# A change to a kernel

A Trainium2 kernel in raw Bass. Each change is traced through the code before it is run; then its result is given, and at the end why.

## The inputs

From the reference program:

~~~python
kernel_name = 'mk_conv_preact_d4_conv_nhwc128_r2_ac10bd'
~~~

The reference program's inputs, by name, type and shape:

~~~text
x: float32 [1, 192, 192, 64]
L0_conv_norm_w: float32 [64]
L0_conv_norm_b: float32 [64]
L0_conv_left_w: float32 [64, 64]
L0_conv_left_b: float32 [64]
L0_conv_right_w: float32 [64, 64]
L0_conv_right_b: float32 [64]
L0_conv_lgate_w: float32 [64, 64]
L0_conv_lgate_b: float32 [64]
L0_conv_rgate_w: float32 [64, 64]
L0_conv_rgate_b: float32 [64]
L0_conv_ogate_w: float32 [64, 64]
L0_conv_ogate_b: float32 [64]
L0_conv_ton_w: float32 [64]
L0_conv_ton_b: float32 [64]
L0_conv_out_w: float32 [64, 64]
L0_conv_out_b: float32 [64]
L1_conv_ln1_g: float32 [64]
L1_conv_ln1_b: float32 [64]
L1_conv_W_proj: float32 [64, 256]
L1_conv_W_gate: float32 [64, 64]
L1_conv_ln2_g: float32 [64]
L1_conv_ln2_b: float32 [64]
L1_conv_W_ab: float32 [64, 64]
L2_conv_ln_w: float32 [64]
L2_conv_ln_b: float32 [64]
L2_conv_w1: float32 [512, 64]
L2_conv_w2: float32 [64, 256]
L3_conv_mask: float32 [1, 192, 192]
L3_conv_norm_g: float32 [64]
L3_conv_norm_b: float32 [64]
L3_conv_norm_out_g: float32 [64]
L3_conv_norm_out_b: float32 [64]
L3_conv_Wa: float32 [64, 64]
L3_conv_ba: float32 [64]
L3_conv_Wb: float32 [64, 64]
L3_conv_bb: float32 [64]
L3_conv_Wga: float32 [64, 64]
L3_conv_bga: float32 [64]
L3_conv_Wgb: float32 [64, 64]
L3_conv_bgb: float32 [64]
L3_conv_Wo: float32 [64, 64]
L3_conv_bo: float32 [64]
L3_conv_Wgo: float32 [64, 64]
L3_conv_bgo: float32 [64]
~~~

## The kernel

This version passes the check below. Parts that the changes do not touch are left out, as marked.

~~~python
from contextlib import ExitStack
import numpy as np
import concourse.bass as bass
from concourse import mybir
F32 = mybir.dt.float32
BF16 = mybir.dt.bfloat16
ALU = mybir.AluOpType
ACT = mybir.ActivationFunctionType
AX = mybir.AxisListType
P = 128
N = 192
C = 64
U = 8
ROW = U * C
TILES = N * N // (P * U)
TILES_A = N // U
COLS = TILES * U
GROUPS = C // 2
QUARTERS = 4
GPQ = GROUPS // QUARTERS
GN_COUNT = float(N * N * 2)
GN_EPS = 1e-5
LN_EPS = 1e-5
ROOT_C = 8.0
PAIRS = U // 2
HALF = U // 2
VALUES = 2 * C
GATES = 3 * C
PROJ = 5 * C
FOLD = PROJ + 2 * C
BIAS_ROWS = 32
BLK = 8
BLOCKS = C // BLK
B_SLOTS = 4
CHANNEL_PAIRS = BLK // 2
HID = 256
FP8_MAX = 448.0
SPLIT = float(2 ** 20)
SUBNORMAL = 1.5 * 2.0 ** 14
TRIANGLES = {0: 0, 1: 1, 3: 2}
LAST = 3
FIRST = 2
RING = 4
NORM_RING = 6
PARTS = {0: (9, 9, 9, 6, 3), 1: (9, 9, 9, 6, 3), 2: (9, 9, 9, 6, 3)}
# ... lines 46 to 52 stand in the diff
    first, start, end = t0 - max(leads), t0 + 2 - min(leads), t0 + n - min(leads)
    turns = 0
    def step(i, buffer, which):
        for lead, f, *ring in stages:
            if which(lead):
                t, m = i(lead), buffer + lead
                f(t, m % 2, m % RING) if ring else f(t, m % 2)
    def peeled(i):
        step(lambda lead: i + lead, i, lambda lead: t0 <= i + lead < t0 + n)
    for i in range(first, start):
        peeled(i)
    if turns:
        with eng.Fori(start, start + turn * (turns - 1) + 1, turn) as i:
            for j in range(turn):
                step(lambda lead: i + (j + lead), start + j, lambda lead: True)
    for i in range(start + turn * turns, end):
        peeled(i)
def wait_free(eng, semaphore, value):
    if not (isinstance(value, int) and value <= 0):
        eng.wait_ge(semaphore, value)
def build(nc, x_in, weights, biases, norms, mask, mlp_norm, w1, w2, out, layers=4):
    with ExitStack() as ctx:
        def sb(name, shape, dt=F32):
            return ctx.enter_context(nc.sbuf_tensor(name, shape, dt))
        def sem(name):
            return ctx.enter_context(nc.semaphore(name))
        x_nat = nc.dram_tensor("x_nat", (N, N, C), F32, kind="Internal").ap()
        x_mid = [nc.dram_tensor(f"x_mid{i}", (TILES, P, ROW), F32, kind="Internal").ap() for i in range(2)]
        gate_dram = nc.dram_tensor("gate_dram", (3 * TILES, P, ROW), F32, kind="Internal").ap()
        pairs = sb("pairs", [P, 2, C, COLS])
        work = sb("work", [P, 11264])
        def part(buf, lo, n, bufs=2):
            return buf[:, lo:lo + n * bufs].rearrange("p (b f) -> p b f", b=bufs)
        xin, normed = part(work, 0, ROW), part(work, 1024, ROW, NORM_RING)
# ... lines 87 to 92 left out
        xres, gate = part(work, 0, ROW, RING), part(work, 8192, ROW, RING)
        xn_out, xnT_out = part(work, 2048, ROW, RING), part(work, 4096, ROW)
# ... lines 95 to 103 left out
        hidden = part(wide, 0, U * HID, RING)
# ... lines 105 to 110 left out
        x_chan = part(work, 1024, ROW, RING)
# ... lines 112 to 132 left out
        stats = sb("stats", [P, RING, PAIRS, 6])
        ln_s = sb("ln_s", [P, RING, 3, U])
# ... lines 135 to 141 left out
        amax_scale = sb("amax_scale", [P, RING, U])
# ... lines 143 to 146 left out
        gn_rstd = sb("gn_rstd", [P, C])
# ... lines 148 to 156 left out
        (s_const,
# ... lines 158 to 161 left out
         x_centred,
         x_scaled,
# ... lines 164 to 166 left out
         rstd_ready,
         xn_ready,
# ... lines 169 to 177 left out
         z_act, z_dve,
         res_loaded,
         out_ready,
         prod_ready,
         xnew_ready,
         xnew_stored,
         shift_ready,
         sq_ready,
         sums_ready,
                  gn_step, gn_deviation, gn_ready, tables,
         anchor_ready,
         h_weights, gn_doubled, column_spread, column_ready,
         x_turned, x_chan_ready, centred_ready, h_moments_ready, h_var_ready, sigma_ready, sigma_turned, sigma_row_ready,
         g_ready, h_step, h_squared,
         hs_ready, habs_ready, hadd_ready, hq_ready,
         qT_ready, sx2_ready,
         acc_ready, relu_ready, acc_used,
         hid_step, hid_scaled, hid_abs, hid_added, hid_q,
         hqT_ready,
         mlp_out_ready, mres_loaded, least_ready, sg_ready,
         wq_cleared, wq_loaded,
         in_moments, in_step, in_summed,
         s_apart) = [sem(f"sem_{k}") for k in range(80)]
        x_loaded, gate_stored, xnew_stored, mres_loaded, qT_ready, hqT_ready = [
            (one, sem(f"sem_odd_{k}")) for k, one in enumerate((x_loaded, gate_stored, xnew_stored, mres_loaded, qT_ready, hqT_ready))]
        b_staged = [sem(f"sem_b_rows_{k}") for k in range(B_SLOTS)]
        res_loaded = [res_loaded] + [sem(f"sem_res_{k}") for k in range(1, RING)]
        x_whole = [sem(f"sem_whole_{k}") for k in range(len(WHOLE))]
        tri_before = {l: sum(k in TRIANGLES for k in range(l)) for l in range(5)}
        def x_base(l):
            return TILES * l
        def input_base(l):
# ... lines 210 to 215 stand in the diff
            return (n - b) * (each // 2) + each
        def tile_landed(dmas, l, t, b, ring=2):
            each = 16 * dmas[l]
            return (t - b) * (each // ring) + (each + all_landed(dmas, l, ring))
        def all_landed(dmas, l, ring=2):
            return TILES // ring * 16 * sum(dmas[:l])
        def tokens(ap):
            return ap.rearrange("p (u c) -> p u c", c=C)
        def over_tokens(ap):
            return ap.unsqueeze(1).to_broadcast([P, U, C])
        def over_channels(ap):
            return ap.unsqueeze(2).to_broadcast([P, U, C])
        def whole_tile(t):
            return x_all[:, bass.ds(t, 1), :].rearrange("p o f -> p (o f)")
        def cols(t):
            return bass.ds(t * U, U)
        def load_b_rows(eng, k, odd):
            for h in range(2):
                for side in range(2):
                    eng.dma_start(b_rows[64 * odd:64 * odd + 64, k % B_SLOTS, side, :, 96 * h:96 * h + 96],
                                  pairs[64 * h:64 * h + 64, side, k * BLK + odd:(k + 1) * BLK:2, N:COLS])\
                        .then_inc(b_staged[k % B_SLOTS], 16)
        block = ctx.enter_context(nc.Block())
        @block.sync
        def _(sp):
            def load_natural(dst, t, free0, signal):
                sp.dma_start(tokens(dst)[0:64], free0[0]).then_inc(signal, 16)
                sp.dma_start(tokens(dst)[64:P], free0[1]).then_inc(signal, 16)
            def lane_rows(t, part_b):
                if part_b:
                    f = (t - TILES_A) * U
                    return [x_nat[bass.ds(f + h * (N // 2), U), P:N, :].rearrange("f l c -> l f c") for h in range(2)]
# ... lines 248 to 253 left out
            def rows_of(buffer, pieces):
                size = P // len(pieces)
                return [(tokens(buffer[size * h:size * h + size]), piece) for h, piece in enumerate(pieces)]
            def x_source(l, t, part_b):
                if l == 0:
                    return [tokens(x_in[t])]
                if l == 1:
                    return lane_rows(t, part_b)
                return [tokens(x_mid[l - 2][t])]
            def x_target(l, t, part_b):
                if l == LAST:
                    return [tokens(out[t])]
                if l == 0:
                    return lane_first_rows(t, part_b)
                return [tokens(x_mid[l - 1][t])]
# ... lines 269 to 281 left out
            def load_x(l, t, b, part_b):
                if l in TRIANGLES:
                    wait_free(sp, x_centred, input_base(l) + t - 1)
                else:
                    wait_free(sp, x_turned, t - 1)
                for dst, src in rows_of(xin[:, b, :], x_source(l, t, part_b)):
                    sp.dma_start(dst, src).then_inc(x_loaded[b], 16)
            def load_residual(l, q, t, r, part_b):
                wait_free(sp, xnew_ready, x_base(l) + t - 3)
                for dst, src in rows_of(xres[:, r, :], x_source(l, t, part_b)):
                    sp.dma_start(dst, src).then_inc(res_loaded[r], 16)
                sp.dma_start(gate[:, r, :], gate_dram[TILES * q + t]).then_inc(res_loaded[r], 16)
            def load_residual_mlp(l, t, b):
                wait_free(sp, xnew_ready, x_base(l) + t - 1)
                for dst, src in rows_of(xres_m[:, b, :], x_source(l, t, False)):
                    sp.dma_start(dst, src).then_inc(mres_loaded[b], 16)
# ... lines 298 to 304 left out
            def store_x(l, t, b, part_b):
                sp.wait_ge(xnew_ready, x_base(l) + t + 1)
                for src, dst in rows_of(new_tile(l, t), x_target(l, t, part_b)):
                    sp.dma_start(dst, src).then_inc(xnew_stored[b], 16)
            for l in range(layers):
# ... lines 310 to 312 left out
                if l in TRIANGLES:
# ... lines 314 to 324 left out
                        load_b_rows(sp, k, 0)
                    sp.wait_ge(chan_done, CHANNEL_PAIRS * BLOCKS * (q + 1))
                    if l == 1:
                        sp.wait_ge(s_quant, 9)
                    for b in range(2):
                        sp.wait_ge(gate_stored[b], 8 * TILES * (q + 1))
                    pipeline(sp, [(3, lambda t, b, r: load_residual(l, q, t, r, in_part_b(l, t)), RING),
                                  (0, lambda t, b: store_x(l, t, b, in_part_b(l, t)))])
                else:
                    pipeline(sp, [(6, lambda t, b: load_x(l, t, b, False)),
                                  (-1, transpose_q)])
                    pipeline(sp, [(-5, lambda t, b: load_residual_mlp(l, t, b)),
                                  (-6, lambda t, b: store_x(l, t, b, False)),
                                  (-3, transpose_hidden)])
            for b in range(2):
                sp.wait_ge(xnew_stored[b], all_landed(X_STORES, layers))
                sp.wait_ge(gate_stored[b], 8 * TILES * tri_before[layers])
        @block.gpsimd
        def _(pool):
            pool.memset(ident[:], 0.0).then_inc(s_const, 1)
            pool.memset(ones[:], 1.0).then_inc(s_const, 1)
            pool.memset(half_power[:], -0.5).then_inc(s_const, 1)
            pool.memset(root_power[:], 0.5).then_inc(s_const, 1)
            pool.memset(table_probe[:], 1.0).then_inc(s_const, 1)
            pool.wait_ge(s_const, 5)
            pool.affine_select(out=ident[:], in_=ident[:], compare_op=ALU.not_equal, fill=1.0, base=0,
                               pattern=[[-1, P]], channel_multiplier=1).then_inc(s_const, 1)
            def shift(src, r, b):
                wait_free(pool, sums_ready, r - 1)
                pool.tensor_tensor(tokens(shifted[:, b, :]), tokens(src), over_tokens(anchor[:]), ALU.subtract)\
                    .then_inc(shift_ready, 1)
            def centre(l, t, b):
# ... lines 357 to 379 stand in the diff
            def update_mlp(l, t, b):
                pool.wait_ge(prod_ready, x_base(l) + t + 1)
                wait_free(pool, xnew_stored[b], tile_landed(X_STORES, l, t - 2, b))
                pool.tensor_tensor(xnew[:, b, :], prod_m[:, b, :], xres_m[:, b, :], ALU.add).then_inc(xnew_ready, 1)
            def shift_new(l, t, b):
                pool.wait_ge(xnew_ready, x_base(l) + t + 1)
                if t == 0:
                    pool.wait_ge(anchor_ready, 1)
                shift(xnew[:, b, :], t, b)
            def mlp_weights():
                pool.wait_ge(out_ready, 2 * TILES)
                pool.memset(work[:, 3072:3072 + 2 * P], 0.0).then_inc(h_weights, 1)
                pool.tensor_tensor(tokens(w_bias), over_tokens(mlp_wb[:, 1, :]), over_channels(ident[:, 0:U]), ALU.mult)                    .then_inc(h_weights, 1)
                pool.memset(w_centre, 0.0).then_inc(h_weights, 1)
                for e in range(2):
                    rows = slice(C * e, C * e + C)
                    pool.wait_ge(h_weights, 3 + e)
                    pool.tensor_scalar(w_centre[rows, rows], ident[rows, rows], 1.0 / C, None, ALU.subtract).then_inc(h_weights, 1)
                pool.wait_ge(h_weights, 5)
                pool.tensor_tensor(w_centre_scale.rearrange("p (e c) -> p e c", e=2), w_centre.rearrange("p (e c) -> p e c", e=2),
                                   mlp_wb[:, 0, :].unsqueeze(1).to_broadcast([P, 2, C]), ALU.mult).then_inc(h_weights, 1)
            def h_sigma(t, b):
                pool.wait_ge(h_var_ready, t + 1)
                wait_free(pool, sigma_turned, t - 1)
                wait_free(pool, h_step, 4 * (t - 2) + 2)
                pool.tensor_tensor(sigma[:, b, 0:U], var_all[:, t, :], root_power[:], ALU.pow).then_inc(sigma_ready, 1)
            def hidden_full_scale(t, b, r):
                pool.wait_ge(hid_step, 3 * t + 2)
                pool.tensor_tensor(sg_all[:, t, :], amax_scale[:, r, :], sx2_all[:, t, :], ALU.mult).then_inc(sg_ready, 1)
            for l in range(layers):
                if l not in TRIANGLES:
                    mlp_weights()
# ... lines 412 to 421 left out
                else:
                    pipeline(pool, [(2, h_sigma)])
                    pipeline(pool, [(-2, hidden_full_scale, RING),
# ... lines 425 to 427 left out
        def _(dve):
# ... lines 429 to 456 left out
            def split_weights():
                dve.wait_ge(s_quant_pe, 1)
                n = 9
                for bank, dst, width in ((2, w1s, 2 * HID), (3, w2s, 2 * C)):
                    rest = w_rest[:, 0:width]
                    n += 5
                    chain(dve.tensor_copy(dst[:, 0, :], ps[:, bank, 0:width]), n - 4)
                    chain(dve.tensor_tensor(rest, ps[:, bank, 0:width], dst[:, 0, :], ALU.subtract), n - 3)
                    chain(dve.tensor_copy(dst[:, 1, :], rest), n - 2)
                    chain(dve.tensor_tensor(rest, rest, dst[:, 1, :], ALU.subtract), n - 1)
                    chain(dve.tensor_copy(dst[:, 2, :], rest), n)
# ... lines 468 to 488 left out
            def moments_of_new(l, k, g):
                lo = sum(PARTS[l + 1][:k])
# ... lines 491 to 510 left out
            def sums_of_parts(n):
# ... lines 512 to 515 left out
                dve.wait_ge(in_moments, sum(len(PARTS[k]) for k in range(n + 1)))
# ... lines 517 to 548 left out
            def group_norm(l):
                base = 9 * l
                def step(ins, k):
                    ins.then_inc(gn_step, 1)
                    dve.wait_ge(gn_step, base + k)
                if l < 3:
                    dve.wait_ge(in_summed, 2 * (l + 1))
                    dve.tensor_scalar(gn_s[:, 5, :], ps[:, 1, 0:GROUPS], 1.0 / GN_COUNT, GN_EPS, ALU.mult, ALU.add).then_inc(gn_step, 5)
                    dve.wait_ge(gn_step, base + 5)
                else:
                    dve.wait_ge(sums_ready, TILES)
                    dve.tensor_reduce(gn_s[:, 0, :], ps[:, SUM, :].rearrange("p (u g e) -> p g u e", u=U, e=2), AX.XY, ALU.add)
                    step(dve.tensor_reduce(gn_s[:, 1, :], ps[:, SQ, :].rearrange("p (u g e) -> p g u e", u=U, e=2), AX.XY, ALU.add), 1)
                    step(dve.tensor_scalar(gn_s[:, 2, :], gn_s[:, 0, :], 1.0 / GN_COUNT, None, ALU.mult), 2)
                    step(dve.tensor_tensor(gn_s[:, 3, :], gn_s[:, 2, :], gn_s[:, 2, :], ALU.mult), 3)
                    step(dve.scalar_tensor_tensor(out=gn_s[:, 4, :], in0=gn_s[:, 1, :], scalar=1.0 / GN_COUNT, in1=gn_s[:, 3, :],
                                                  op0=ALU.mult, op1=ALU.subtract), 4)
                    step(dve.tensor_scalar(gn_s[:, 5, :], gn_s[:, 4, :], 0.0, GN_EPS, ALU.max, ALU.add), 5)
                mean = gn_s[:, 2, :].unsqueeze(2).to_broadcast([P, GROUPS, 2])
                if l < 3:
                    step(dve.tensor_copy(gn_mean[:].rearrange("p (g e) -> p g e", e=2), mean), 6)
                else:
                    step(dve.tensor_tensor(gn_mean[:].rearrange("p (g e) -> p g e", e=2), anchor[:].rearrange("p (g e) -> p g e", e=2),
                                           mean, ALU.add), 6)
                dve.wait_ge(gn_deviation, l + 1)
                step(dve.reciprocal(gn_s[:, 7, :], gn_s[:, 6, :]), 7)
                step(dve.tensor_tensor(gn_s[:, 0, :], gn_s[:, 7, :], gn_s[:, 7, :], ALU.mult), 8)
                step(dve.scalar_tensor_tensor(out=gn_s[:, 1, :], in0=gn_s[:, 0, :], scalar=-0.5, in1=gn_s[:, 5, :],
                                              op0=ALU.mult, op1=ALU.mult), 9)
                dve.scalar_tensor_tensor(out=gn_rstd[:].rearrange("p (g e) -> p g e", e=2),
                                         in0=gn_s[:, 1, :].unsqueeze(2).to_broadcast([P, GROUPS, 2]), scalar=1.5,
                                         in1=gn_s[:, 7, :].unsqueeze(2).to_broadcast([P, GROUPS, 2]),
                                         op0=ALU.add, op1=ALU.mult).then_inc(gn_ready, 1)
# ... lines 582 to 587 stand in the diff
                    dve.tensor_copy(gn_pair[:, 0, :, :], twice(gn_rstd[:])).then_inc(gn_doubled, 1)
                    dve.scalar_tensor_tensor(out=gn_pair[:, 1, :, :], in0=twice(gn_mean[:]), scalar=-1.0, in1=twice(gn_rstd[:]),
                                             op0=ALU.mult, op1=ALU.mult).then_inc(gn_doubled, 1)
                    dve.wait_ge(column_spread, 1)
                    dve.tensor_copy(gn_column[:], ps[:, COLUMN_BANK, 0:2]).then_inc(column_ready, 1)
            def centre(l, t, b):
                dve.wait_ge(x_loaded[b], tile_landed(X_LOADS, l, t, b))
                dve.tensor_tensor(tokens(normed[:, t, :]), tokens(xin[:, b, :]), over_tokens(gn_mean[:]), ALU.subtract)\
                    .then_inc(x_centred, 1)
            def ln_source(side, t, r):
                if side == 0:
                    return lambda u: normed[:, t % NORM_RING, u * C:(u + 1) * C]
                return lambda u: pairs[:, 0, :, bass.ds(t * U + u, 1)].rearrange("p c o -> p (c o)")
            def ln_pair(side, t, r, k):
                if side == 0:
                    return normed[:, t % NORM_RING, 2 * k * C:(2 * k + 2) * C].rearrange("p (e c) -> p c e", e=2)
                return pairs[:, 0, :, bass.ds(t * U + 2 * k, 2)]
            def of_stats(t, what):
                return stats[:, t % RING, :, :].rearrange("p k (e s) -> p (k e) s", s=3)[:, :, what]
            def output_weights(q):
                dve.wait_ge(s_fold, 13 if q else 5)
                if q == 0:
                    dve.memset(w_out, 0.0).then_inc(w_step, 1)
                    dve.wait_ge(w_step, 1)
                for h in range(2):
                    rows = slice(C * h, C * h + C)
                    dve.tensor_copy(w_out[rows, C * h:C * h + C], wfold[rows, q, PROJ:PROJ + C])
                dve.tensor_scalar(tokens(bias_row), wbias[0:BIAS_ROWS, q, PROJ:].unsqueeze(1).to_broadcast([BIAS_ROWS, U, C]),
                                  1.0 / BIAS_ROWS, None, ALU.mult).then_inc(w_step, 1)
            def ln_moments(l, side, t, b, r, which=range(PAIRS)):
                if side == 0 and which[0] == 0:
                    dve.wait_ge(x_scaled, input_base(l) + t + 1)
                for k in which:
                    last = dve.bn_stats(stats[:, t % RING, k, :], ln_pair(side, t, r, k))
                if which[-1] == PAIRS - 1:
                    last.then_inc(ln_step, 1)
            def small(t, k):
                return ln_s[:, t % RING, k, :]
            def ln_var(l, side, t, b):
                dve.wait_ge(ln_step, tr_base(l, side) + t + 1)
                dve.tensor_scalar(small(t, VAR), of_stats(t, 2), C * LN_EPS, None, ALU.add).then_inc(var_ready, 1)
            def ln_shift(l, t, b):
                dve.wait_ge(rstd_ready, tr_base(l, 0) + t + 1)
                wait_free(dve, xn_act, tr_base(l, 0) + t - 3)
                dve.scalar_tensor_tensor(out=small(t, SHIFT), in0=of_stats(t, 1), scalar=-1.0, in1=small(t, RSTD),
                                         op0=ALU.mult, op1=ALU.mult).then_inc(shift_step, 1)
            def normalise(l, side, dst, t, b, r, part_=None):
                n = tr_base(l, side) + t
                src = ln_source(side, t, r)
                if side == 0:
                    dve.wait_ge(shift_step, input_base(l) + t + 1)
                else:
                    dve.wait_ge(rstd_ready, n + 1)
                if l in TRIANGLES:
                    wait_free(dve, xnT_psum, tr_base(l, side) + t + 1 - dst.shape[1])
                count = DVE_TOKENS[l, side]
                for u in {None: range(count), 0: range(1), 1: range(1, count)}[part_]:
                    to, rstd = dst[:, r % dst.shape[1], u * C:(u + 1) * C], small(t, RSTD)[:, u:u + 1]
                    if side == 0:
                        last = dve.tensor_scalar(to, src(u), rstd, small(t, SHIFT)[:, u:u + 1], ALU.mult, ALU.add)
                    else:
                        last = dve.tensor_scalar(to, src(u), rstd, None, ALU.mult)
                if part_ != 0:
                    last.then_inc(xn_ready, 1)
# ... lines 652 to 660 stand in the diff
                bank = PAIR_BANKS[n % 3]
                u0 = 2 * pair
                dst = pairs[:].rearrange("p s c n -> p (s c) n")
                gates = sig[:, b, :].rearrange("p (u g) -> p u g", u=U)
                dve.wait_ge(sig_ready, n + 1)
                if l == 3:
                    for u in range(2):
                        last = dve.scalar_tensor_tensor(
                            out=dst[:, :, bass.ds(t * U + (u0 + u), 1)].rearrange("p k o -> p (k o)"),
                            in0=ps[:, bank + u, 0:VALUES], scalar=mask_sb[:, t * U + u0 + u:t * U + u0 + u + 1],
                            in1=gates[:, u0 + u, 0:2 * C], op0=ALU.mult, op1=ALU.mult)
                else:
                    last = dve.tensor_tensor(dst[:, :, bass.ds(t * U + u0, 2)].rearrange("p k u -> p u k"),
                                             ps[:, bank:bank + 2, 0:VALUES], gates[:, u0:u0 + 2, 0:2 * C], ALU.mult)
                last.then_inc(pair_stored, 1)
            def move_products(q, k):
                for j in range(1, CHANNEL_PAIRS, 2):
                    dve.wait_ge(chan_done, CHANNEL_PAIRS * (BLOCKS * q + k) + j + 1)
                    dve.tensor_copy(pairs[:, 0, k * BLK + 2 * j:k * BLK + 2 * j + 2, :], ps[:, 2 * j:2 * j + 2, 0:COLS]).then_inc(z_dve, 1)
            def gated(l, t, b, r):
                q = TRIANGLES[l]
                dve.wait_ge(out_ready, TILES * q + t + 1)
                dve.wait_ge(res_loaded[r], tile_landed(RES_LOADS, l, t, r, RING))
                dve.tensor_tensor(gate[:, r, :], ps[:, b, :], gate[:, r, :], ALU.mult).then_inc(prod_ready, 1)
            def update(l, t, b, r):
                dve.wait_ge(prod_ready, x_base(l) + t + 1)
                ahead = KEPT if l < 2 else 2
                if t >= ahead:
                    dve.wait_ge(xnew_stored[b], tile_landed(X_STORES, l, t - ahead, b))
                dve.tensor_tensor(new_tile(l, t), gate[:, r, :], xres[:, r, :], ALU.add).then_inc(xnew_ready, 1)
            def h_moments(t, b):
                dve.wait_ge(centred_ready, t + 1)
                for k in range(PAIRS):
                    last = dve.bn_stats(stats[:, t % RING, k, :],
# ... lines 695 to 699 left out
            def h_amax(t, b):
                dve.wait_ge(g_ready, t + 1)
                dve.tensor_reduce(tok[:, 0, :], tokens(ps[:, H_BANK + b, :]), AX.X, ALU.max, apply_absolute_value=True)\
# ... lines 703 to 713 left out
            def h_rescale(t, b):
                dve.wait_ge(h_step, 4 * t + 4)
                dve.tensor_tensor(tokens(h_scaled[:, b, :]), tokens(ps[:, H_BANK + b, :]), over_channels(tok[:, 2, :]), ALU.mult)\
# ... lines 717 to 759 left out
                dve.wait_ge(hid_step, 3 * t + 2)
                wait_free(dve, hid_scaled, 2 * (t - 1))
                dve.reciprocal(rescale[:, b, :], amax_scale[:, r, :]).then_inc(hid_step, 1)
            def hidden_add(half, t, b):
                part_ = slice(half * HALF * HID, (half + 1) * HALF * HID)
                dve.wait_ge(hid_abs, 2 * t + half + 1)
                dve.scalar_tensor_tensor(out=scaled[:, b, part_], in0=magic[:, b, part_], scalar=SUBNORMAL, in1=scaled[:, b, part_],
                                         op0=ALU.max, op1=ALU.add).then_inc(hid_added, 1)
            def hidden_round(half, t, b):
                part_ = slice(half * HALF * HID, (half + 1) * HALF * HID)
                dve.wait_ge(hid_added, 2 * t + half + 1)
                if half == 0:
                    wait_free(dve, hqT_ready[b], 16 * (t // 2))
                dve.scalar_tensor_tensor(out=q_hid[:, b, part_], in0=magic[:, b, part_], scalar=SUBNORMAL, in1=scaled[:, b, part_],
                                         op0=ALU.max, op1=ALU.subtract).then_inc(hid_q, 1)
            def mlp_update(l, t, b):
                dve.wait_ge(mlp_out_ready, t + 1)
                dve.wait_ge(sg_ready, t + 1)
                wait_free(dve, xnew_ready, x_base(l) + t - 1)
                dve.wait_ge(mres_loaded[b], landed(16, t, b))
                dve.tensor_tensor(tokens(prod_m[:, b, :]), tokens(ps[:, O_BANK, :]),
                                  sg_all[:, bass.ds(t, 1), :].rearrange("p o u -> p (o u)").unsqueeze(2).to_broadcast([P, U, C]),
                                  ALU.mult).then_inc(prod_ready, 1)
            for l in range(layers):
                group_norm(l)
                dve.wait_ge(gn_ready, l + 1)
                if l == 0:
                    fold_biases(0, 2, fold_tmp[:, 0, :], 4)
                if l in TRIANGLES:
                    q = TRIANGLES[l]
                    output_weights(q)
                    moments = lambda which: (3, lambda t, b, r: ln_moments(l, 0, t, b, r, which), RING)
# ... lines 792 to 800 stand in the diff
                        if l == 1 and 4 <= k < 7:
                            (scale_rows, round_rows, merge_scales)[k - 4]()
                        if l == 0 and k == 2:
                            for b in range(2):
                                dve.wait_ge(gate_stored[b], 8 * TILES)
                        if l == 0 and k in (2, 4):
                            scale_weights(k // 2, fold_ein[:, k // 2 - 1, :])
                    dve.wait_ge(z_act, CHANNEL_PAIRS // 2 * BLOCKS * (q + 1))
                    dve.wait_ge(z_dve, CHANNEL_PAIRS // 2 * BLOCKS * (q + 1))
                    pipeline(dve, layer_norm(l, 1, xn_out, 3, [(0, lambda t, b, r: gated(l, t, b, r), RING),
                                                                (0, lambda t, b, r: update(l, t, b, r), RING),
                                                                (0, lambda t, b: beside_update(l, t))]))
                    if l < 2:
                        for g in range(GROUPS):
                            moments_of_new(l, 4, g)
                        sums_of_parts(l + 1)
                    if l == 1:
                        dve.tensor_copy(anchor[:].rearrange("p (g e) -> p g e", e=2),
                                        gn_s[:, 2, :].unsqueeze(2).to_broadcast([P, GROUPS, 2])).then_inc(anchor_ready, 1)
                else:
                    split_weights()
                    pipeline(dve, [(0, h_amax), (2, h_moments),
                                   (0, h_clip), (2, h_var),
                                   (0, h_scale), (-1, h_add), (0, h_inverse), (-1, h_round), (0, h_rescale)])
                    squares_of_scales()
                    for b in range(2):
                        dve.wait_ge(qT_ready[b], 8 * TILES)
                    pair = lambda pp: (0, lambda t, b, r: hidden_product(pp, t, b, r), RING)
                    round_ = lambda half: (-3, lambda t, b: hidden_round(half, t, b))
                    add = lambda half: (-3, lambda t, b: hidden_add(half, t, b))
                    least_scales()
                    pipeline(dve, [pair(0), (-6, lambda t, b: mlp_update(l, t, b)),
                                   add(0), pair(1), (-1, hidden_amax, RING),
                                   pair(2), (-1, hidden_row_scale, RING), round_(0), (-1, hidden_inverse, RING), add(1),
                                   pair(3), round_(1)])
        @block.scalar
        def _(act):
# ... lines 838 to 843 left out
            def evacuate_xnT(dst, m, t, b, free_sem, free_value, added):
                act.wait_ge(xnT_psum, m + 1)
                if not (isinstance(t, int) and t < 2):
                    wait_free(act, free_sem, free_value)
                act.activation(dst[:, b, :], ps[:, T_BANK + b, :], ACT.Copy, bias=added).then_inc(xnT_ready, 1)
            def normalise(l, side, dst, dst_used, t, b, r, part_=0, parts=1):
                n = tr_base(l, side) + t
                if part_ == 0:
                    if side == 0:
                        act.wait_ge(shift_step, input_base(l) + t + 1)
                    else:
                        act.wait_ge(rstd_ready, n + 1)
                    dst_used(t)
                    if side:
                        apart()
                first = DVE_TOKENS[l, side]
                bound = lambda k: U - (U - first) * (parts - k) // parts
                for u in range(bound(part_), bound(part_ + 1)):
                    to, rstd = dst[:, r % dst.shape[1], u * C:(u + 1) * C], ln_s[:, t % RING, RSTD, u:u + 1]
                    if side == 0:
                        last = act.activation(to, normed[:, t % NORM_RING, u * C:(u + 1) * C], ACT.Identity, scale=rstd, bias=ln_s[:, t % RING, SHIFT, u:u + 1])
                    else:
                        last = act.activation(to, pairs[:, 0, :, bass.ds(t * U + u, 1)].rearrange("p c o -> p (c o)"), ACT.Copy, scale=rstd)
                if part_ == parts - 1:
                    last.then_inc(xn_act, 1)
# ... lines 869 to 878 left out
            def store_gate(q, t, b):
                act.wait_ge(sig_ready, PAIRS * (TILES * q + t + 1))
                act.dma_start(tokens(gate_dram[TILES * q + t]),
# ... lines 882 to 928 left out
            for l in range(layers):
                load_table(ACT.Sqrt)
                group_deviation(l)
                if l in TRIANGLES:
# ... lines 933 to 935 left out
                    xn_transposed = lambda side: lambda t: wait_free(act, xnT_psum, tr_base(l, side) + t - (1, 3)[side])
                    third = lambda k, lead: (lead, lambda t, b, r: normalise(l, 0, xn, xn_transposed(0), t, b, r, k, 3), RING)
                    gate_of = lambda pair: (0, lambda t, b: gates(q, pair, t, b))
                    pipeline(act, [gate_of(0), (-1, lambda t, b: store_gate(q, t, b)),
                                   third(2, 1), gate_of(1),
                                   (1, lambda t, b: evacuate_xnT(xnT_in, tr_base(l, 0) + t, t, b, proj_ready, PAIRS * (TILES * q + t - 1), 1.0 / ROOT_C)),
# ... lines 942 to 956 left out
                    pipeline(act, [(1, lambda t, b: evacuate_xnT(xnT_out, tr_base(l, 1) + t, t, b, out_ready, TILES * q + t - 1, 0.0)),
                                   (3, lambda t, b, r: normalise(l, 1, xn_out, xn_transposed(1), t, b, r), RING)])
                else:
                    pipeline(act, [(-1, h_abs), (4, evacuate_channels, RING), (1, evacuate_sigma)])
# ... lines 961 to 963 left out
                    scale = lambda half: (-2, lambda t, b, r: hidden_scale(half, t, b, r), RING)
                    absolute = lambda half: (-2, lambda t, b: hidden_abs(half, t, b))
                    pipeline(act, [pair(0), scale(0),
                                   pair(1), absolute(0),
                                   pair(2), scale(1),
                                   pair(3), absolute(1), (-6, lambda t, b: square(t, b))])
        @block.tensor
        def _(pe):
            pe.wait_ge(s_const, 6)
            def add_to_sums(t, r, b, which=(SUM, SQ)):
                pe.wait_ge(sq_ready, r + 1)
                first = isinstance(t, int) and t == 0
                end = isinstance(t, int) and t == TILES - 1
                for bank in which:
                    src = shifted if bank == SUM else squares
                    last = pe.matmul(ps[:, bank, :], ones[:], src[:, b, :], start=first, stop=end, skip_group_check=True)
                if SQ in which:
                    last.then_inc(sums_ready, 1)
            def sum_bias_products(bank, tmp):
                pe.matmul(ps[:, bank, 0:FOLD], ones[0:C, :], tmp[0:C, :], start=True, stop=True).then_inc(s_fold_pe, 1)
            pe.wait_ge(s_fold, 2)
            sum_bias_products(2, fold_tmp[:, 0, :])
            def total_moments(n):
                for k in range(2):
                    pe.wait_ge(in_step, 7 * n + (2, 7)[k])
                    pe.matmul(ps[:, k, 0:GROUPS], ones[:], in_sums[:, k, :], start=True, stop=True).then_inc(in_summed, 1)
            total_moments(0)
            def transpose_weights():
                pe.wait_ge(s_quant, 9)
                for j in range(4):
                    pe.transpose(ps[:, 2, j * P:(j + 1) * P], wq_y[:, j * P:(j + 1) * P], ident[:])
                for j in range(2):
                    last = pe.transpose(ps[:, 3, j * C:(j + 1) * C], wq_y[0:C, 512 + j * P:512 + (j + 1) * P], ident[0:C, 0:C])
                last.then_inc(s_quant_pe, 1)
# ... lines 998 to 1004 stand in the diff
                    last = pe.transpose(ps[:, T_BANK + b, k * P:(k + 1) * P], src[:, k * P:(k + 1) * P], ident[:])
                last.then_inc(xnT_psum, 1)
            def project(l, pair, t, b):
                q = TRIANGLES[l]
                n = PAIRS * (TILES * q + t) + pair
                if pair == 0:
                    pe.wait_ge(xnT_ready, tr_base(l, 0) + t + 1)
                wait_free(pe, pair_stored, n - 2)
                for odd in range(2):
                    rows = slice(C * odd, C * odd + C)
                    last = pe.matmul(ps[:, PAIR_BANKS[n % 3] + odd, 0:PROJ], xnT_in[rows, b, pair * P:(pair + 1) * P],
                                     wfold[rows, q, 0:PROJ], start=True, stop=True)
                last.then_inc(proj_ready, 1)
            def multiply(q, k):
                slot = k % B_SLOTS
                if k == 0:
                    pe.wait_ge(pair_stored, PAIRS * TILES * (q + 1))
                def bank_moved(c):
                    if k and c % 2 == 0:
                        pe.wait_ge((z_act, z_dve)[c // 2 % 2], CHANNEL_PAIRS // 2 * (BLOCKS * q + k - 1) + c // 4 + 1)
                def done(c, last):
                    if c % 2:
                        last.then_inc(chan_done, 1)
                def half_rows(c):
                    rows = slice(64 * (c % 2), 64 * (c % 2) + 64)
                    return b_rows[rows, slot, 1, c // 2, :], b_rows[rows, slot, 0, c // 2, :]
                def main_first_rows(first):
                    for c in range(BLK):
                        if first:
                            bank_moved(c)
                        last = pe.matmul(ps[:, c, 0:N], pairs[:, 1, k * BLK + c, 0:P], pairs[:, 0, k * BLK + c, 0:N],
# ... lines 1036 to 1071 left out
            def project_out(l, t, b):
# ... lines 1073 to 1075 left out
                pe.wait_ge(xnT_ready, tr_base(l, 1) + t + 1)
# ... lines 1077 to 1132 left out
            for l in range(layers):
                if l in TRIANGLES:
# ... lines 1135 to 1137 left out
                    pipeline(pe, [(0, lambda t, b: project(l, 0, t, b)),
                                  (0, lambda t, b: project(l, 1, t, b)),
                                  (1, lambda t, b, r: transpose_xn(l, 0, t, b, r), RING),
# ... lines 1141 to 1154 left out
                    pipeline(pe, [(0, lambda t, b: project_out(l, t, b)),
                                  (1, lambda t, b, r: transpose_xn(l, 1, t, b, r), RING)])
                    if l < 2:
                        total_moments(l + 1)
                else:
# ... lines 1160 to 1165 left out
                    pipeline(pe, [(4, turn_x), (3, centred, RING), (1, turn_sigma), (1, weighted, RING), (1, biased)])
# ... lines 1167 to 1214 left out
~~~

## The check

Each version is built for the chip and then run in the instruction-level simulator with its race detector on. The run must end, and the outputs must be finite and agree with the reference within bounds. A version can fail by a data race, a semaphore race, a deadlock, NaN or inf, wrong values, a read of memory that it has not written, or a refusal by the build. The simulator fills memory that was never written with NaN and refuses most reads of bytes that still belong to an earlier tile.

## Change 1, to the kernel above

~~~diff
--- before.py
+++ after.py
@@ -46,7 +46,7 @@
 KEPT = 18
 WHOLE = [(0, 9), (9, 18), (18, 27), (27, 33), (33, 36)]
 X_LOADS, RES_LOADS, X_STORES = (1, 2, 1, 1), (2, 3, 0, 2), (2, 1, 1, 1)
-DVE_TOKENS = {(0, 0): 3, (0, 1): 1, (1, 0): 3, (1, 1): 1, (2, 0): 1, (3, 0): 2, (3, 1): 1}
+DVE_TOKENS = {(0, 0): 3, (0, 1): 0, (1, 0): 3, (1, 1): 0, (2, 0): 1, (3, 0): 2, (3, 1): 1}
 def pipeline(eng, stages, n=TILES, t0=0):
     leads = [stage[0] for stage in stages]
     turn = RING if any(len(stage) > 2 for stage in stages) else 2
@@ -210,6 +210,8 @@
             return TILES * TRIANGLES[l]
         def new_tile(l, t):
             return x_kept[:, t % KEPT, :] if l < 2 else xnew[:, t % 2, :]
+        def xn_base(l, side):
+            return TILES * sum(DVE_TOKENS[k, e] > 0 for k, e in ((0, 0), (0, 1), (1, 0), (1, 1), (3, 0), (3, 1)) if (k, e) < (l, side))
         def tr_base(l, side):
             return TILES * (2 * TRIANGLES[l] + side)
         def landed(each, n, b):
@@ -357,23 +359,26 @@
                 if isinstance(t, int) and t < FIRST:
                     return
                 pool.wait_ge(x_loaded[b], tile_landed(X_LOADS, l, t, b))
-                if isinstance(t, int) and t == 0:
-                    pool.wait_ge(gn_ready, l + 1)
+                if t == FIRST:
+                    pool.wait_ge(x_centred, input_base(l) + FIRST)
                 if t >= NORM_RING:
-                    pool.wait_ge(xn_ready, tr_base(l, 0) + t - NORM_RING + 1)
+                    pool.wait_ge(xn_ready, xn_base(l, 0) + t - NORM_RING + 1)
                     pool.wait_ge(xn_act, tr_base(l, 0) + t - NORM_RING + 1)
                 pool.tensor_tensor(tokens(normed[:, t % NORM_RING, :]), tokens(xin[:, b, :]), over_tokens(gn_mean[:]), ALU.subtract)\
                     .then_inc(x_centred, 1)
             def scale(l, t, b):
+                if t < FIRST:
+                    return
                 pool.wait_ge(x_centred, input_base(l) + t + 1)
-                if isinstance(t, int) and t == 0:
-                    pool.wait_ge(gn_ready, l + 1)
+                if t == FIRST:
+                    pool.wait_ge(x_scaled, input_base(l) + FIRST)
                 pool.tensor_tensor(tokens(normed[:, t % NORM_RING, :]), tokens(normed[:, t % NORM_RING, :]), over_tokens(gn_rstd[:]), ALU.mult)\
                     .then_inc(x_scaled, 1)
             def token_rstd(l, side, t, b):
                 n = tr_base(l, side) + t
                 pool.wait_ge(var_ready, n + 1)
-                wait_free(pool, xn_ready, n - 3)
+                if DVE_TOKENS[l, side] and t >= RING:
+                    pool.wait_ge(xn_ready, xn_base(l, side) + t - RING + 1)
                 wait_free(pool, xn_act, n - 3)
                 pool.tensor_tensor(ln_s[:, t % RING, RSTD, :], ln_s[:, t % RING, VAR, :], half_power[:, 0:U], ALU.pow)\
                     .then_inc(rstd_ready, 1)
@@ -582,6 +587,10 @@
                 if l in TRIANGLES:
                     for t in range(FIRST):
                         centre(l, t, t % 2)
+                        dve.wait_ge(x_centred, input_base(l) + t + 1)
+                        dve.wait_ge(gn_ready, l + 1)
+                        dve.tensor_tensor(tokens(normed[:, t, :]), tokens(normed[:, t, :]), over_tokens(gn_rstd[:]), ALU.mult)\
+                            .then_inc(x_scaled, 1)
                 if l not in TRIANGLES:
                     twice = lambda ap: ap.unsqueeze(1).to_broadcast([P, 2, C])
                     dve.wait_ge(gn_ready, l + 1)
@@ -652,9 +661,9 @@
             def layer_norm(l, side, dst, lead, big=()):
                 big = list(big)
                 at = lambda f: lambda t, b: f(l, side, t, b)
+                tokens_of = [(lead, lambda t, b, r: normalise(l, side, dst, t, b, r), RING)] if DVE_TOKENS[l, side] else []
                 return [(lead + 1, lambda t, b, r: ln_moments(l, side, t, b, r), RING),
-                        (lead + 1, at(ln_var)), *big[:1],
-                        (lead, lambda t, b, r: normalise(l, side, dst, t, b, r), RING), *big[1:]]
+                        (lead + 1, at(ln_var)), *big[:1], *tokens_of, *big[1:]]
             def store_pair(l, pair, t, b):
                 q = TRIANGLES[l]
                 n = PAIRS * (TILES * q + t) + pair
@@ -792,9 +801,9 @@
                     scaled_tokens = lambda part_: (2, lambda t, b, r: normalise(l, 0, xn, t, b, r, part_), RING)
                     store = lambda pair: (0, lambda t, b: store_pair(l, pair, t, b))
                     pipeline(dve, [moments((0, 1)), store(0),
-                                   moments((2, 3)), (3, lambda t, b: ln_var(l, 0, t, b)), store(1),
-                                   (2, lambda t, b: ln_shift(l, t, b)), scaled_tokens(0), store(2),
-                                   scaled_tokens(1), store(3)])
+                                   moments((2, 3)), (2, lambda t, b: ln_shift(l, t, b)), (3, lambda t, b: ln_var(l, 0, t, b)),
+                                   scaled_tokens(0), store(1),
+                                   scaled_tokens(1), store(2), store(3)])
                     dve.wait_ge(pair_stored, PAIRS * TILES * (q + 1))
                     for k in range(BLOCKS):
                         move_products(q, k)
@@ -998,7 +1007,8 @@
             def transpose_xn(l, side, t, b, r):
                 m = tr_base(l, side) + t
                 src = xn_out[:, r, :] if side else xn[:, b, :]
-                pe.wait_ge(xn_ready, tr_base(l, side) + t + 1)
+                if DVE_TOKENS[l, side]:
+                    pe.wait_ge(xn_ready, xn_base(l, side) + t + 1)
                 pe.wait_ge(xn_act, tr_base(l, side) + t + 1)
                 wait_free(pe, xnT_ready, m - 1)
                 for k in range(PAIRS):
~~~

### Trace

1. The hunks, in order.
 - `DVE_TOKENS`: (0,1) and (1,1) go from 1 to 0. This affects the writers of `xn_out` and the increments of `xn_ready`.
 - New `xn_base(l, side)`: a base for `xn_ready` counts.
 - Pool `centre`: the `gn_ready` wait goes, a wait on `x_centred` at t == FIRST comes, and the `xn_ready` base changes.
 - Pool `scale`: tiles 0 and 1 are skipped, and a wait on `x_scaled` is added at t == FIRST.
 - Pool `token_rstd`: the `xn_ready` wait becomes conditional. It guards `ln_s`.
 - `group_norm`: the vector engine scales `normed` slots 0 and 1 and increments `x_scaled`.
 - `layer_norm`: the `normalise` stage is dropped when the count is 0.
 - First pipeline of the vector engine: `ln_shift` moves before `ln_var`, and `store(1)` and `store(2)` move later.
 - `transpose_xn`: the `xn_ready` wait becomes conditional.

2. Counts of `xn_ready`. TILES = 192*192/1024 = 36. The vector engine's `normalise` increments once per tile, at its last part. Phases with tokens are (0,0), (1,0), (3,0) and (3,1), in that order. `xn_base(0,0)` = 0, `xn_base(1,0)` = 36, `xn_base(3,0)` = 72 and `xn_base(3,1)` = 108. For l = 1, t = 6, Pool `centre` waits for 36 + 6 - 6 + 1 = 37, which is the first tile of that phase. The last `transpose_xn(3,1,35)` waits for 144, which equals 4*36. The MLP layer calls no `normalise`. The printed counts agree.

3. Do all eight tokens of `xn_out` still get written? On ScalarE `first` = 0 and parts = 1, so bound(0) = 8 - 8 = 0 and bound(1) = 8. All of u = 0..7 are written, then `xn_act` rises. `transpose_xn` still waits on `xn_act`. Slot reuse: `dst_used(t)` waits `xnT_psum` at tr_base + t - 3, meaning tile t-4 is transposed, and the ring is 4. The reader and the writer are both ordered.

4. Side 0, first tiles. The vector engine runs `centre(0)`, waits `x_centred` at base + 1, waits `gn_ready`, multiplies and increments `x_scaled`; the same follows for tile 1. Pool `centre(2)` waits `x_centred` >= base + 2, so no Pool increment can stand in for a vector one. Pool `scale(2)` waits `x_scaled` >= base + 2, and those increments follow the `gn_ready` wait, so `gn_mean` and `gn_rstd` are complete. `load_x` of tile 2 wants `x_centred` of base + 1, which the vector engine supplies without needing tile 2. There is no cycle and no mixed count. The multiply's operands are SBUF fp32 on one start partition.

5. Side 0 reorder. At iteration i the vector engine now runs `ln_shift(i+2)`, then `ln_var(i+3)`. `ln_shift(i+2)` needs `rstd_ready` for i+2, hence `ln_var(i+2)`, issued one iteration earlier. `normalise(i+2)` follows and waits on `shift_step` of that tile. `store_pair` keeps pair order 0, 1, 2, 3, so `pair_stored` counts hold. `project` runs up to three pairs ahead and waits n - 2. Nothing in the printed lines waits backwards.

6. VAR and RSTD reuse on side 0. `ln_var(t)` writes `ln_s[:, t % 4, VAR]`, which Pool's `token_rstd(t-4)` reads. Just before it, `ln_shift(t-1)` waits `rstd_ready` for tile t-1, so Pool has finished t-4. RSTD is protected by Pool's waits: `xn_act` n - 3 for ScalarE and `xn_ready` base + t - 3 for the vector engine. Closed for side 0.

7. The same question on side 1 of layers 0 and 1, where a stage with waits was removed. The dropped `normalise` began with `dve.wait_ge(rstd_ready, n + 1)`. What now orders `ln_var(t)` behind `token_rstd(t-4)`? The stages are now `ln_moments` (lead 4), `ln_var` (lead 4), `gated`, `update` and `beside_update` (lead 0). `ln_moments` waits only `if side == 0`. `ln_var` waits only on `ln_step`, which the vector engine itself raises.

8. Middle trip, t = 20, iteration 16. Iteration 15 ran `gated(15)`, which waits for `out_ready` of tile 15. `project_out(15)` waits on `xnT_ready` of 15, which is ScalarE's `evacuate_xnT(15)` at its iteration 14. ScalarE's iteration 13 already ran `normalise(16)`, which waits `rstd_ready` of tile 16. The Trainium skill's PSUM page calls the ScalarE queue strict FIFO, so the wait precedes that evacuation. Pool's read of VAR for tile 16 is therefore done before `ln_var(20)`. The steady state closes.

9. First trips. `pipeline` starts at t0 - max(leads) = -4, and `turns = 0` leaves all loops unrolled. The vector engine runs:
 - i = -4: moments(0), var(0) into slot 0
 - i = -3: moments(1), var(1) into slot 1
 - i = -2: moments(2), var(2) into slot 2
 - i = -1: moments(3), var(3) into slot 3
 - i = 0: moments(4), var(4) into slot 0, and only then `gated(0)`

 No `gated` precedes `ln_var(4)`, so the chain of step 8 does not exist for t = 4. For t = 5, `gated(0)` implies ScalarE's wait for tile 1, so that one closes.

10. Is there another edge for t = 4? The write is `dve.tensor_scalar(small(t, VAR), ...)` into `ln_s[:, 0, VAR, :]`. The read is Pool's `pool.tensor_tensor(ln_s[:, t % RING, RSTD, :], ln_s[:, t % RING, VAR, :], half_power[:, 0:U], ALU.pow)` for tile 0, after `var_ready`. That semaphore orders var(0) before the read, not the read before var(4). The vector engine's last outside waits are `z_act` and `z_dve`, before the pipeline; they concern product moves and cannot follow a read that depends on var(0). Before the change, `normalise(0)`, `(1)` and `(2)` at i = -3 to -1 waited on `rstd_ready` for those tiles; that supplied the edge. The order now rests on Pool being faster than four tiles of moments. Layer 1 repeats the case.

11. Remaining places. `stats` slots are written and read by the vector engine alone on side 1, with `ln_step` between writer and reader. The next layer's `ln_var` slots follow `gated(35)`, which covers all reads. Side 1 of layer 3 keeps `normalise`, hence its edge. The side-1 loops of Pool are among lines left out; no placement of `token_rstd(0)` there adds a wait on the vector engine.

12. Forecast: semaphore counts and data values are consistent, and no cycle is visible. The one fault is the unordered pair on `ln_s` slot 0, VAR, between the vector engine's `ln_var(4)` and Pool's `token_rstd(0)`, met first on side 1 of layer 0. In time the read probably comes first, so values would survive; an ordering-based race detector would still report a data race.

Verdict before the run: it fails with a data race (chance of passing: 27 in 100).

### Result

The version failed with a data race.

~~~text
RaceCondition: Single-core race (core 0)
WRITE(ln_s) without proper synchronization with prior op READ(ln_s) which is Pool instruction #116, but this WRITE is only synchronized with Pool instructions through #115.
Prior Instruction I-1794 :  PL TensorTensor wait:S[sem_16]>=33 out=[dt.float32@ln_s_set+8:[[96, 128], [1, 8]]] in=[dt.float32@ln_s_set:[[96, 128], [1, 8]], dt.float32@half_power_set:[[8, 128], [1, 8]]] op=AluOpType.pow  update:S[sem_14]++1
Current Instruction I-4470 : DVE TensorScalarPtr wait:S[sem_11]>=41 out=[dt.float32@ln_s_set:[[96, 128], [1, 8]]] in=[dt.float32@stats_set+2:[[96, 128], [3, 8]], 0.00064] op0=AluOpType.add reverse0=False op1=AluOpType.bypass reverse1=False apply_transpose=False is_tensor_scalar_addr=False is_scalar_tensor_tensor=False is_tensor_tensor_scan=False negate_second_output=False  update:S[sem_13]++1
~~~

## Trying a fix

Step 10 found this. The DVE wait for 41 is `ln_step` 36 + 4 + 1, so `ln_var(4)`; the Pool wait for 33 is `xn_act` 36 - 3, so `token_rstd(0)`, instruction #116. `ln_var` must wait for Pool's read of tile t - 4.

~~~diff
--- before.py
+++ after.py
@@ -634,4 +634,6 @@
                 return ln_s[:, t % RING, k, :]
             def ln_var(l, side, t, b):
+                if t >= RING:
+                    dve.wait_ge(rstd_ready, tr_base(l, side) + t - RING + 1)
                 dve.wait_ge(ln_step, tr_base(l, side) + t + 1)
                 dve.tensor_scalar(small(t, VAR), of_stats(t, 2), C * LN_EPS, None, ALU.add).then_inc(var_ready, 1)
~~~

For t = 4 the wait is `rstd_ready` >= 37, exactly the increment of `token_rstd(0)`, and layer 1 gets the same edge. Side 0 already waits for more through `ln_shift(t-1)`. Pool needs only `var_ready` of tile t - 4 and older `xn_act` counts, so no cycle should arise. Earlier slot users finish before each phase's first four tiles. A hidden fault in layers 1 to 3, or in lines left out, remains the main risk. Chance of passing: 87 in 100.

The patched version passed the check.

The run confirms that the edge closes the race and brings no deadlock in the simulator; the patched version was not run on a chip. The patch cures the fault and keeps the change. Elsewhere the wait repeats order already held: by `ln_shift` on side 0, by `normalise` on side 1 of layer 3, and by the chain behind `gated` for tiles 5 and later on side 1 of layers 0 and 1. "Pool needs only `var_ready`" and `xn_act` is false where `DVE_TOKENS` is nonzero: `token_rstd` then also waits, from tile 4 on, for `xn_ready` of an older tile.

## Why change 1 failed

The rule is in the Trainium skill's architecture overview: engines run in parallel and synchronize only through semaphores. Before the change, `dve.wait_ge(rstd_ready, n + 1)` in `normalise` protected the slot. A chip is exposed too: if Pool lagged, tile 0's `pow` would read tile 4's variance. How likely that is was not run.

The trace in hindsight. Steps 9 and 10 decided it: they found that no `gated` precedes `ln_var(4)` and named the exact pair of accesses. Steps 7 and 12 gave the layer and side.

The `xn_ready` bases 0, 36, 72 and 108 and the final 144 of step 2 hold, as do step 8's chain for tile 20 and step 9's closure for tile 5.

Step 11 left Pool's side-1 loop unseen, but the message bears out that it gives the vector engine no edge. The patched version keeps the printed counting changes, which settles the doubts of steps 2 to 6 for the simulator only.

To carry over. When a stage is dropped, list the waits it held and check which later accesses, ring-slot reuse among them, they ordered. Trace the pipeline's first trips separately, since a later stage that orders the steady state may not yet have run.
